# Typed-edge graph network: batch normalisation, neighbour sums over two further hops

A Trainium2 kernel in raw Bass, and a series of changes to it. Each change is traced through the code, then its result is given.

The kernel normalises node features, projects them once per edge type into `typed_table`, and then sums rows over edges for three passes (`k` from 0 to `HOPS`), each pass after the first reading a table that the previous one stored. `pool` gathers table rows into the `RING` slots of `rows`, the Vector engine builds one-hot matrices, the Tensor engine multiplies the two into PSUM, and the Vector engine adds the results into `acc`; the Scalar engine stages and normalises batches, and SP moves nodes and tables. The Vector engine also computes `uneven`, which every engine loads to choose between a plain looped branch (`If`) and a scheduled, unrolled branch (`Else`) for evenly spread edges. The engines are ordered against each other by hand-counted semaphores: counts rise monotonically, and a wait names the total that must have been reached. The helper `Steps` keeps such a count in Python while the program is traced.

## The inputs

The reference program's inputs, by name, type and shape:

~~~text
x: float32 [12500, 128]
src: int32 [212500]
dst: int32 [212500]
edge_type_2: int32 [212500]
L0_gnn_W_data: float32 [128, 128]
L0_gnn_b_data: float32 [128]
L0_gnn_W_control: float32 [128, 128]
L0_gnn_b_control: float32 [128]
L0_gnn_W_self: float32 [128, 128]
L0_gnn_b_self: float32 [128]
~~~

## The kernel

This version passes the check below. Parts that the changes do not touch are left out, as marked.

~~~python
from contextlib import ExitStack
import concourse.bass as bass
from concourse import mybir
P = 128
CHUNKS = 8
GROUP = CHUNKS * P
RING = 4
EARLY = 4
WINDOW = 80
NODE_BLOCKS = 4
BATCH = NODE_BLOCKS * P
PAIR = 2
PAIR_NODES = PAIR * P
MESSAGES = 4
LOADS = 5
EDGE_STEP = 24
TILES_AT_ONCE = 4
STRIP = 12
PER_SET = 12
SETS_PER_BATCH = 12
DENSE_BATCHES = 4
DENSE_SETS = SETS_PER_BATCH * DENSE_BATCHES
PER_BANK = SETS_PER_BATCH // 4
SPLITS = 3
UNIT = 5
UNITS_KEPT = 3
STRIP_START = 12
STRIPS_PER_SLOT = 3
PIECES = ((0, 42), (42, 84), (84, 98))
DENSE_SLOTS = 116
MERGES_PER_SLOT = 12
XIN = 3
MARGIN = 48
DEGREES = 816
FAR = 1 << 20
EPS = 1e-5
HOPS = 2
# ... lines 38 to 40 left out
ALU = mybir.AluOpType
ACT = mybir.ActivationFunctionType
AX_X = mybir.AxisListType.X
ds = bass.ds
class Steps:
    def __init__(self, engine, semaphore):
        self.engine, self.semaphore, self.done = engine, semaphore, 0
    def then_wait(self, instruction):
        instruction.then_inc(self.semaphore, 1)
        self.done += 1
        self.engine.wait_ge(self.semaphore, self.done)
def gnn_kernel(nc, x, src, dst, edge_type, w_data, b_data, w_control, b_control, w_self, b_self, out):
    n_nodes, features = x.shape
# ... lines 54 to 84 left out
    def size_of(group):
        return last_size if group == groups - 1 else CHUNKS
# ... lines 87 to 89 left out
    def expected(group):
        return group * GROUP * n_nodes / n_edges
    def closed_before(group):
        return max(0, int((expected(group) - MARGIN) // BATCH))
# ... lines 94 to 100 left out
    def slot_of_step(step):
        return next(i for i in range(hop_groups) if step_end[i] > step)
# ... lines 103 to 117 left out
    for slot, s in sorted(wanted):
        hop_events.append((max(slot, hop_events[-1][0] + 2 if hop_events else 0), s))
    events = [list(zip(first_slots, range(total))), hop_events, hop_events]
    event_of = [{s: k * total + i for i, (_, s) in enumerate(events[k])} for k in range(HOPS + 1)]
    def rotated_before(group):
        return sum(slot < group for slot in first_slots)
    highest = []
    for g in range(groups):
        top = rotated_before(g) * BATCH + DEGREES - WINDOW
        assert expected(g) + MARGIN <= top
        if g < dense_groups:
            assert expected(g) + MARGIN <= mixed * BATCH - WINDOW - STRIP
            top = min(top, mixed * BATCH - WINDOW - STRIP)
        highest.append(top)
    typed_table = nc.dram_tensor("typed_table", (2 * real_blocks * P, P), F32, kind="Internal").ap()
    tables = [typed_table] + [nc.dram_tensor(f"hop_table{n}", (padded, P), F32, kind="Internal").ap() for n in range(HOPS)]
    parts = [nc.dram_tensor(f"parts{n}", (total * NODE_BLOCKS, P, SPLITS * P), BF16, kind="Internal").ap() for n in range(HOPS)]
    resid = nc.dram_tensor("resid", (padded, P), F32, kind="Internal").ap()
    strips = nc.dram_tensor("strips", (DENSE_SETS, P, real_blocks, set_columns), BF16, kind="Internal").ap()
    base_dram = nc.dram_tensor("base_dram", (1, groups), I32, kind="Internal").ap()
    chunk_dram = nc.dram_tensor("chunk_dram", (1, chunks), I32, kind="Internal").ap()
    with ExitStack() as ctx:
        def sbuf(name, shape, dtype=F32):
            return ctx.enter_context(nc.sbuf_tensor(name, [P, *shape], dtype))
        def semaphore(name):
            return ctx.enter_context(nc.semaphore(name))
        def semaphores(name, n):
            return [semaphore(f"{name}{i}") for i in range(n)]
        acc = sbuf("acc", [padded])
        index = sbuf("index", [chunks], I32)
        local = sbuf("local", [chunks])
# ... lines 149 to 156 left out
        def region(start, size, dtype=F32):
            assert start + size <= big_words
            view = big[:, start:start + size]
            return view if dtype == F32 else view.bitcast(dtype)
# ... lines 161 to 179 left out
        degrees = [region(degree_start + n * DEGREES, DEGREES) for n in range(2)]
        all_degrees = region(0, padded)
        unit_strips = [region(n * unit_words, unit_words, BF16).rearrange("p (c b w) -> p c b w", c=SETS_PER_BATCH, b=UNIT)
                       for n in range(UNITS_KEPT)]
        unit_parts = [region(UNITS_KEPT * unit_words + n * part_words, part_words, BF16).rearrange("p (b f) -> p b f", b=UNIT)
                      for n in range(UNITS_KEPT)]
        dense_sums = region(UNITS_KEPT * (unit_words + part_words), 4 * bank_columns)
        staged = sbuf("staged", [BATCH])
        fresh = sbuf("fresh", [BATCH])
        left = sbuf("left", [BATCH])
        scaled = sbuf("scaled", [2, BATCH])
        xin = sbuf("xin", [XIN, BATCH])
        split = sbuf("split", [2, NODE_BLOCKS, SPLITS, P], BF16)
        zeros = sbuf("zeros", [1])
        one = sbuf("one", [1])
        one_short = sbuf("one_short", [2], BF16)
        identity = sbuf("identity", [P])
        w_types = sbuf("w_types", [2 * P])
        w_own = sbuf("w_own", [P])
        b_types = sbuf("b_types", [2 * P])
        b_own = sbuf("b_own", [1])
        batch_bn = sbuf("batch_bn", [NODE_BLOCKS, 6])
        batch_means = sbuf("batch_means", [NODE_BLOCKS])
        batch_skew = sbuf("batch_skew", [NODE_BLOCKS])
        batch_squares = sbuf("batch_squares", [NODE_BLOCKS])
# ... lines 205 to 232 left out
        def bank(name, n):
            return ctx.enter_context(nc.psum_tensor(name, [P, n, 512], F32))
# ... lines 235 to 239 left out
        weights_in = semaphore("weights_in")
        x_in = semaphores("x_in", LOADS)
        src_in = semaphore("src_in")
        type_in = semaphore("type_in")
        dst_in = semaphore("dst_in")
        padded_x = semaphore("padded_x")
        padded_edges = semaphore("padded_edges")
        filled = semaphore("filled")
        limits_made = semaphore("limits_made")
        iota_made = semaphore("iota_made")
        identity_made = semaphore("identity_made")
        count_made = semaphore("count_made")
        weights_turned = semaphore("weights_turned")
        weights_copied = semaphore("weights_copied")
        x_measured = semaphore("x_measured")
        variance_ready = semaphore("variance_ready")
        spread_ready = semaphore("spread_ready")
        norm_ready = semaphore("norm_ready")
        step = semaphore("step")
        pool_step = semaphore("pool_step")
        h_ready = semaphore("h_ready")
        h_turned = semaphore("h_turned")
        h_copied = semaphore("h_copied")
        typed_summed = semaphore("typed_summed")
        message_ready = semaphore("message_ready")
        message_stored = semaphores("message_stored", MESSAGES)
        own_kept = semaphore("own_kept")
        sources_ready = semaphore("sources_ready")
        dst_ready = semaphore("dst_ready")
        min_ready = semaphore("min_ready")
        min_turned = semaphore("min_turned")
        base_made = semaphore("base_made")
        base_stored = semaphore("base_stored")
        base_in = semaphore("base_in")
        edges_turned = semaphore("edges_turned")
        edges_copied = semaphore("edges_copied")
        worst_ready = semaphore("worst_ready")
        worst_turned = semaphore("worst_turned")
        prepared = semaphore("prepared")
        degrees_cleared = semaphore("degrees_cleared")
        rows_landed = semaphores("rows_landed", RING)
        hot_ready = semaphore("hot_ready")
        summed = semaphore("summed")
        added = semaphore("added")
        index_halved = semaphore("index_halved")
        keys_ready = semaphore("keys_ready")
        strip_hot_ready = semaphore("strip_hot_ready")
        strip_made = semaphore("strip_made")
        strip_kept = semaphore("strip_kept")
        strips_stored = semaphores("strips_stored", 2)
        unit_in = semaphores("unit_in", UNITS_KEPT)
        unit_used = semaphore("unit_used")
        dense_done = semaphore("dense_done")
        dense_kept = semaphore("dense_kept")
        merged = semaphore("merged")
        xin_in = semaphores("xin_in", XIN)
        stage_ready = semaphore("stage_ready")
        acc_cleared = semaphore("acc_cleared")
        stage_turned = semaphore("stage_turned")
        turned_used = semaphore("turned_used")
        degree_cut = semaphore("degree_cut")
        degree_turned = semaphore("degree_turned")
        degree_read = semaphore("degree_read")
        batch_variance = semaphore("batch_variance")
        batch_root = semaphore("batch_root")
        batch_norm = semaphore("batch_norm")
        batch_step = semaphore("batch_step")
        fresh_ready = semaphore("fresh_ready")
        scaled_ready = semaphore("scaled_ready")
        high_ready = semaphore("high_ready")
        left_ready = semaphore("left_ready")
        middle_ready = semaphore("middle_ready")
        split_ready = semaphore("split_ready")
        resid_ready = semaphore("resid_ready")
# ... lines 314 to 317 left out
        rest_index = semaphore("rest_index")
        rest_landed = semaphore("rest_landed")
        rest_hot = semaphore("rest_hot")
        rest_summed = semaphore("rest_summed")
        rest_added = semaphore("rest_added")
        rest_step = semaphore("rest_step")
        rest_done = semaphore("rest_done")
        events_all = (HOPS + 1) * total
        stores = HOPS * total
        def in_blocks(ap, n=NODE_BLOCKS):
            return ap.rearrange("p (b f) -> p b f", b=n)
        def over_features(ap, n):
            return ap[:, 0:n].unsqueeze(2).to_broadcast([P, n, P])
        def held(s):
            return min(NODE_BLOCKS, real_blocks - s * NODE_BLOCKS)
        def counting(n, columns):
            return count_up[:, 0:columns].unsqueeze(1).to_broadcast([P, n, columns])
        def of_batch(table, s):
            return table[s * BATCH:(s + 1) * BATCH, :].rearrange("(b p) f -> p b f", p=P)
        def count_of(n, ring, place):
            return (n - place + ring - 1) // ring if n > place else 0
        def table_need(k):
            return [16 * count_of(k * total, 2, parity) for parity in range(2)]
        def chunks_of_slot(i):
            first = (i - STRIP_START) * STRIPS_PER_SLOT
            return range(max(first, 0), min(max(first + STRIPS_PER_SLOT, 0), dense_chunks))
        assert chunks_of_slot(groups - 2).stop == dense_chunks
        def steps_of_slot(i):
            return range(step_end[i - 1] if i else 0, step_end[i])
        def merges_of_slot(i):
            for q in range(DENSE_BATCHES):
                if merge_start[q] <= i < merge_end[q]:
                    first = (i - merge_start[q]) * MERGES_PER_SLOT
                    return q, range(first, min(first + MERGES_PER_SLOT, batch_chunks))
            return 0, range(0)
        def merged_before(k, i):
            n = (k - 1) * dense_chunks
            for q in range(DENSE_BATCHES):
                n += min(batch_chunks, max(0, i - merge_start[q]) * MERGES_PER_SLOT)
            return n
        def unit_loads(i):
            if i < 0:
                return range(0, UNITS_KEPT)
            last = [v for v in range(UNITS_KEPT, DENSE_BATCHES * units)
                    if slot_of_step(last_step_of_unit(v - UNITS_KEPT)) == i]
            return last
        def last_step_of_unit(v):
            q, u = divmod(v, units)
            return q * real_blocks + min((u + 1) * UNIT, real_blocks) - 1
        def event_at(k, slot):
            for n, (at, s) in enumerate(events[k]):
                if at == slot:
                    return k * total + n, s
            return None
        def slots_of(k):
            return groups if k == 0 else hop_groups
        LAST = 5
# ... lines 375 to 380 left out
        def _(sp):
            def edges(raw, array, landed):
                by_tile = raw.rearrange("p (k e) -> p k e", k=tiles)
                sp.dma_start(by_tile[:, 0:tiles - 1, :],
                             array[0:last_edge].rearrange("(k p e) -> p k e", p=P, e=P)).then_inc(landed, 16)
                if full_rows:
                    sp.dma_start(by_tile[0:full_rows, tiles - 1, :],
                                 array[last_edge:last_edge + full_rows * P].rearrange("(p e) -> p e", e=P)
                                 ).then_inc(landed, 16)
                if odd_edges:
                    sp.dma_start(by_tile[full_rows:full_rows + 1, tiles - 1, 0:odd_edges],
                                 array[n_edges - odd_edges:n_edges].rearrange("(p e) -> p e", p=1)
                                 ).then_inc(landed, 16)
            def nodes(n):
                first, end = n * load, min((n + 1) * load, whole)
                sp.dma_start(in_blocks(x_all[:, first * P:end * P], end - first),
                             x[first * P:end * P, :].rearrange("(b p) f -> p b f", p=P)).then_inc(x_in[n], 16)
                if n == LOADS - 1:
                    sp.dma_start(x_all[0:tail, whole * P:(whole + 1) * P], x[whole * P:n_nodes, :]).then_inc(x_in[n], 16)
# ... lines 400 to 421 left out
            def load_nodes(n, k, s, before):
                place = n % XIN
                if n >= XIN:
                    if n - XIN < stores:
                        sp.wait_ge(resid_stored[place], 16 * count_of(n - XIN + 1, XIN, place))
                    else:
                        sp.wait_ge(scaled_ready, n - XIN + 1)
                if k == 0:
                    first, end = s * NODE_BLOCKS, min((s + 1) * NODE_BLOCKS, whole)
# ... lines 431 to 438 left out
            def store_nodes(n, k, s, splits):
                if k < HOPS:
                    sp.wait_ge(scaled_ready, n + 1)
                    sp.dma_start(of_batch(tables[k + 1], s), in_blocks(scaled[:, n % 2, :])).then_inc(table_stored[n % 2], 16)
                    sp.wait_ge(resid_ready, n + 1)
                    sp.dma_start(of_batch(resid, s), in_blocks(xin[:, n % XIN, :])).then_inc(resid_stored[n % XIN], 16)
                    if splits:
# ... lines 446 to 449 left out
                first, end = s * NODE_BLOCKS, min((s + 1) * NODE_BLOCKS, whole)
                sp.wait_ge(scaled_ready, n + 1)
                sp.dma_start(out[first * P:end * P, :].rearrange("(b p) f -> p b f", p=P),
                             in_blocks(scaled[:, n % 2, 0:(end - first) * P], end - first)).then_inc(out_stored[n % 2], 16)
# ... lines 454 to 456 left out
            def out_all():
                for parity in range(2):
                    of_out = [n for n in range(stores, events_all) if n % 2 == parity]
                    extra = event_of[HOPS][total - 1] % 2 == parity
                    sp.wait_ge(out_stored[parity], 16 * (len(of_out) + extra))
            sp.wait_ge(prepared, 1)
            flag = sp.value_load(uneven[0:1, 0:1], min_val=0, max_val=1)
            with sp.If(flag > 0):
# ... lines 465 to 471 left out
                def store_set(q):
                    sp.wait_ge(strip_kept, len(PIECES) * PER_SET * (q + 1))
                    sp.dma_start(strips[q].rearrange("p b w -> p (b w)"), staging[q % 2].rearrange("p b c w -> p (b c w)")
                                 ).then_inc(strips_stored[q % 2], 16)
# ... lines 476 to 491 left out
                def load_event(k, n, s):
                    load_nodes(n, k, s, event_of[k - 1][s] if k else None)
# ... lines 494 to 515 left out
                            store_nodes(leaving[0], k, leaving[1], k < HOPS)
                        if coming:
                            load_event(k, *coming)
                out_all()
                sp.nop()
        @block.gpsimd
        def _(pool):
            pool.memset(zeros[:, :], 0.0).then_inc(filled, 1)
            pool.memset(one[:, :], 1.0).then_inc(filled, 1)
            pool.memset(one_short[:, :], 1.0).then_inc(filled, 1)
            pool.memset(identity[:, :], 0.0).then_inc(filled, 1)
            pool.iota(iota, pattern=[[1, 512]], base=0, channel_multiplier=0).then_inc(iota_made, 1)
            pool.wait_ge(filled, 4)
            pool.affine_select(out=identity[:, :], in_=identity[:, :], compare_op=ALU.not_equal, fill=1.0,
                               base=0, pattern=[[-1, P]], channel_multiplier=1).then_inc(identity_made, 1)
            pool.memset(acc[:, real_blocks * P:padded], 0.0).then_inc(filled, 1)
            pool.memset(xin[:, :, :], 0.0).then_inc(filled, 1)
            for row, values in ((lowest_row, lowest), (highest_row, highest)):
                first = 0
                for g in range(1, groups + 1):
                    if g == groups or values[g] != values[first]:
                        last = pool.memset(row[0:1, first:g], float(values[first]))
# ... lines 538 to 553 left out
            def gather(o):
                k, group = places[o]
                for c in range(size_of(group)):
                    chunk = group * CHUNKS + c
                    pool.indirect_dma_start(
                        out=rows[:, o % RING, c, :], out_offset=None, in_=tables[k],
                        in_offset=bass.IndirectOffsetOnAxis(ap=index[:, chunk:chunk + 1], axis=0)).then_inc(rows_landed[o % RING], 16)
            for i in range(MESSAGES):
                pool.wait_ge(message_stored[i], 16 * count_of(pairs, MESSAGES, i))
            pool.wait_ge(edges_copied, rounds)
            for o in range(EARLY):
                gather(o)
            pool.wait_ge(prepared, 1)
            flag = pool.value_load(uneven[0:1, 0:1], min_val=0, max_val=1)
            with pool.If(flag > 0):
                for o in range(EARLY):
                    pool.wait_ge(rows_landed[o], landed_by[o])
                for k in range(HOPS + 1):
                    if k:
                        pool.wait_ge(index_halved, 1)
                        for parity in range(2):
                            pool.wait_ge(table_stored[parity], table_need(k)[parity])
                    with pool.Fori(0, groups) as g:
                        uses = g + (k * groups + 1)
                        pool.compute_val(uses)
                        pool.wait_ge(prepared, 1)
                        pool.wait_ge(rest_index, uses)
                        for c in range(CHUNKS):
                            pool.indirect_dma_start(
                                out=rows[:, 0, c, :], out_offset=None, in_=tables[k],
                                in_offset=bass.IndirectOffsetOnAxis(ap=ring_index[:, c:c + 1], axis=0)).then_inc(rest_landed, 16)
                pool.nop()
            with pool.Else():
                for o in range(EARLY, n_places):
                    k, group = places[o]
                    if k and o == first_of[k]:
# ... lines 590 to 595 left out
        def edge_round(i):
            n = i - (EDGE_STEP + 2)
            return n if 0 <= n < 2 * rounds else None
        def tiles_of_round(n):
            first = n % rounds * TILES_AT_ONCE
            return range(first, min(first + TILES_AT_ONCE, tiles))
        @block.scalar
        def _(act):
# ... lines 604 to 610 left out
            def normalise(into, values, scales, biases, n):
                for b in range(n):
                    last = act.activation(into[:, b * P:(b + 1) * P], values[:, b * P:(b + 1) * P], ACT.Relu,
                                          bias=biases[:, b:b + 1], scale=scales[:, b:b + 1])
                return last
            def make_h(i):
                if i >= 2:
                    act.wait_ge(h_turned, i - 1)
                normalise(normed[i % 2], x_all[:, i * PAIR_NODES:(i + 1) * PAIR_NODES], rstd[:, i * PAIR:(i + 1) * PAIR],
                          shift[:, i * PAIR:(i + 1) * PAIR], PAIR).then_inc(h_ready, 1)
            def copy_h(i):
                if i >= 2:
                    act.wait_ge(typed_summed, i - 1)
                act.wait_ge(h_turned, i + 1)
                act.copy(normed_t[i % 2], pair_turned[i % 2]).then_inc(h_copied, 1)
# ... lines 626 to 631 left out
            def stage(n, k, s, adds, merges):
# ... lines 633 to 639 left out
                part = acc[:, s * BATCH:(s + 1) * BATCH]
                act.activation(staged[:, 0:columns], part[:, 0:columns], ACT.Relu if k == 0 else ACT.Copy).then_inc(stage_ready, 1)
                if k < HOPS:
                    act.wait_ge(stage_ready, n + 1)
                    act.copy(part, zeros[:, 0:1].to_broadcast([P, BATCH])).then_inc(acc_cleared, 1)
            def finish(n, k, s, splits):
                if k == 0:
                    act.wait_ge(batch_variance, n + 1)
                    act.activation(batch_spread[:, :, :], batch_spread[:, :, :], ACT.Sqrt).then_inc(batch_root, 1)
                    act.wait_ge(batch_norm, n + 1)
                    if n:
                        act.wait_ge(resid_ready, n)
                    normalise(fresh, xin[:, n % XIN, :], batch_rstd[:, 0, :], batch_shift, held(s)).then_inc(fresh_ready, 1)
                if splits:
                    columns = held(s)
                    act.wait_ge(scaled_ready, n + 1)
                    if n >= 2:
                        act.wait_ge(split_stored[n % 2], 16 * (n // 2))
                    act.copy(split[:, n % 2, 0:columns, 0, :], in_blocks(scaled[:, n % 2, :])[:, 0:columns, :]).then_inc(high_ready, 1)
                    act.wait_ge(left_ready, n + 1)
                    act.copy(split[:, n % 2, 0:columns, 1, :], in_blocks(left[:, :])[:, 0:columns, :]).then_inc(middle_ready, 1)
            act.wait_ge(prepared, 1)
            flag = act.value_load(uneven[0:1, 0:1], min_val=0, max_val=1)
            with act.If(flag > 0):
                for k in range(HOPS + 1):
                    if k:
                        act.wait_ge(index_halved, 1)
                    with act.Fori(0, groups) as g:
                        act.wait_ge(rest_done, g + (k * groups + 1))
                        act.copy(ring_index[:, :], index[:, ds(g * CHUNKS, CHUNKS)]).then_inc(rest_index, 1)
                    act.wait_ge(rest_done, (k + 1) * groups + 1)
                    for s in range(total):
                        stage(k * total + s, k, s, 0, 0)
# ... lines 673 to 675 left out
                def keep_strips(c):
                    q, place = divmod(c, PER_SET)
                    for p, (first, end) in enumerate(PIECES):
                        if place == 0 and p == 0 and q >= 2:
                            act.wait_ge(strips_stored[q % 2], 16 * (q // 2))
                        act.wait_ge(strip_made, len(PIECES) * c + p + 1)
                        act.copy(staging[q % 2][:, first:end, place, :],
                                 wide[:, p, 0:(end - first) * STRIP].rearrange("p (b w) -> p b w", w=STRIP)).then_inc(strip_kept, 1)
                def keep_sums(nth):
                    if nth:
                        act.wait_ge(merged, nth * batch_chunks)
                    for j in range(4):
                        act.wait_ge(dense_done, 4 * nth + j + 1)
                        act.copy(dense_sums[:, j * bank_columns:(j + 1) * bank_columns], wide[:, j, 0:bank_columns]
                                 ).then_inc(dense_kept, 1)
# ... lines 691 to 710 left out
        def _(pe):
# ... lines 712 to 716 left out
            def turn_h(i):
                pe.wait_ge(h_ready, i + 1)
                if i >= 2:
                    pe.wait_ge(h_copied, i - 1)
                for b in range(PAIR):
                    last = pe.transpose(pair_turned[i % 2][:, b * P:(b + 1) * P], normed[i % 2][:, b * P:(b + 1) * P], identity[:, :])
                last.then_inc(h_turned, 1)
            def type_h(i):
                pe.wait_ge(h_copied, i + 1)
                if i >= 2:
                    pe.wait_ge(own_kept, i - 1)
                for b in range(PAIR):
                    pe.matmul(sums_bank[:, i % 2, b * 2 * P:(b + 1) * 2 * P], normed_t[i % 2][:, b * P:(b + 1) * P],
                              w_types[:, :], start=True, stop=True)
                pe.matmul(wide[:, i % 2, 0:PAIR_NODES], w_own[:, :], normed_t[i % 2], start=True, stop=True).then_inc(typed_summed, 1)
            def turn_edges(n):
                if n == 0:
                    pe.wait_ge(sources_ready, 1)
                pe.wait_ge(base_made if n == 0 else edges_copied, 2 if n == 0 else n)
                for t in tiles_of_round(n):
                    raw = raw_type if n < rounds else raw_dst
                    last = pe.transpose(wide[:, 3, t % TILES_AT_ONCE * P:(t % TILES_AT_ONCE + 1) * P],
                                        raw.bitcast(F32)[:, t * P:(t + 1) * P], identity[:, :])
                last.then_inc(edges_turned, 1)
# ... lines 741 to 753 left out
                last = pe.transpose(wide[0:1, 3, n * P:(n + 1) * P], worst[:, n:n + 1], identity[:, :])
            last.then_inc(worst_turned, 1)
            def sums(bank, slot, size, hots, columns):
                for c in range(size):
                    last = pe.matmul(sums_bank[:, bank, 0:columns], rows[:, slot, c, :], hots[:, c, :],
                                     start=(c == 0), stop=(c == size - 1))
                return last
            def count_edges(bank, size, hots, columns):
                for c in range(size):
                    upper = hots[:, c, :].bitcast(BF16).rearrange("p (w t) -> p w t", t=2)[:, :, 1]
                    last = pe.matmul(sums_bank[0:1, bank, P:P + columns], one_short[:, 0:1], upper,
                                     start=(c == 0), stop=(c == size - 1))
                return last
            def finish(n, k, s, counted):
                if k == 0:
                    if counted is None:
                        pe.wait_ge(degree_cut, n + 1)
                    if n:
                        pe.wait_ge(degree_read, n)
                    for b in range(held(s)):
                        row = degrees[s % 2][0:1, b * P:(b + 1) * P] if counted is None else counted[0:1, s * BATCH + b * P:s * BATCH + (b + 1) * P]
                        last = pe.matmul(wide[:, 3, b:b + 1], row, one[0:1, 0:1], start=True, stop=True)
                    last.then_inc(degree_turned, 1)
                pe.wait_ge(stage_ready, n + 1)
                if n:
                    pe.wait_ge(turned_used, n)
                for b in range(held(s)):
                    last = pe.transpose(turned[:, b * P:(b + 1) * P], staged[:, b * P:(b + 1) * P], identity[:, :])
                last.then_inc(stage_turned, 1)
            pe.wait_ge(prepared, 1)
            flag = pe.value_load(uneven[0:1, 0:1], min_val=0, max_val=1)
            with pe.If(flag > 0):
                for k in range(HOPS + 1):
                    with pe.Fori(0, groups) as g:
                        landed = g * (16 * CHUNKS) + (k * groups + 1) * 16 * CHUNKS
                        pe.compute_val(landed)
                        pe.wait_ge(prepared, 1)
                        pe.wait_ge(rest_landed, landed)
                        with pe.Fori(0, real_blocks) as w:
                            pe.wait_ge(rest_hot, g * real_blocks + w + (k * groups * real_blocks + 1))
                            last = sums(0, 0, CHUNKS, wide_hot, P)
                            if k == 0:
                                last = count_edges(0, CHUNKS, wide_hot, P)
                            last.then_inc(rest_summed, 1)
                    pe.wait_ge(rest_done, (k + 1) * groups + 1)
                    for s in range(total):
                        finish(k * total + s, k, s, all_degrees)
# ... lines 801 to 862 left out
        def _(dve):
            chain = Steps(dve, step)
            done = chain.then_wait
            dve.memset(x_all[:, whole * P:real_blocks * P], 0.0).then_inc(padded_x, 1)
            for raw, value in ((raw_src, 0), (raw_type, 0), (raw_dst, FAR)):
# ... lines 868 to 870 left out
            def measure(statistics, values, n):
                for b in range(n):
                    last = dve.bn_stats(statistics[:, b, :], values[:, b * P:(b + 1) * P])
                return last
# ... lines 875 to 896 left out
            def add_biases(i):
                if i >= MESSAGES:
                    dve.wait_ge(message_stored[i % MESSAGES], 16 * (i // MESSAGES))
                dve.wait_ge(typed_summed, i + 1)
                dve.tensor_tensor(in_blocks(messages[i % MESSAGES], PAIR), in_blocks(sums_bank[:, i % 2, :], PAIR), biases, ALU.add
                                  ).then_inc(message_ready, 1)
                dve.tensor_scalar(acc[:, i * PAIR_NODES:(i + 1) * PAIR_NODES], wide[:, i % 2, 0:PAIR_NODES], b_own[:, 0:1], None, ALU.add
                                  ).then_inc(own_kept, 1)
            def find_bases():
                dve.wait_ge(min_turned, 1)
                by_chunk = wide[0:tiles, 3, 0:P]
                done(dve.tensor_reduce(group_min[0:tiles, :], by_chunk.rearrange("k (g c) -> k g c", c=CHUNKS), AX_X, ALU.min))
                dve.tensor_scalar(group_base[0:tiles, :], group_min[0:tiles, :], float(n_nodes - 1), 0.0, ALU.min, ALU.max
                                  ).then_inc(base_made, 1)
                dve.tensor_scalar(chunk_base[0:tiles, :], by_chunk, float(n_nodes - 1), 0.0, ALU.min, ALU.max
                                  ).then_inc(base_made, 1)
# ... lines 913 to 929 left out
            def bases(n):
                return base_all[:, 0:n].unsqueeze(2).to_broadcast([P, n, CHUNKS])
# ... lines 932 to 936 left out
            dve.tensor_reduce(worst[:, 0:1], inside, AX_X, ALU.max)
            done(dve.tensor_tensor(key, key, chunk_all, ALU.subtract))
            dve.tensor_reduce(worst[:, 1:2], key, AX_X, ALU.max).then_inc(worst_ready, 1)
            dve.wait_ge(limits_made, 2)
            below, above = spare_row[0:1, 0:groups], spare_row[0:1, groups:2 * groups]
            dve.tensor_tensor(below, base_row[0:1, :], lowest_row[0:1, :], ALU.subtract)
            done(dve.tensor_tensor(above, highest_row[0:1, :], base_row[0:1, :], ALU.subtract))
            dve.tensor_reduce(checks[0:1, 2:3], below, AX_X, ALU.min)
            done(dve.tensor_reduce(checks[0:1, 3:4], above, AX_X, ALU.min))
            done(dve.tensor_scalar(checks[0:1, 2:4], checks[0:1, 2:4], 0.0, None, ALU.is_lt))
            dve.wait_ge(worst_turned, 1)
            dve.tensor_reduce(checks[0:1, 0:1], wide[0:1, 3, 0:P], AX_X, ALU.max)
            done(dve.tensor_reduce(checks[0:1, 1:2], wide[0:1, 3, P:2 * P], AX_X, ALU.max))
            dve.tensor_scalar(checks[0:1, 0:1], checks[0:1, 0:1], float(WINDOW), None, ALU.is_ge)
            done(dve.tensor_scalar(checks[0:1, 1:2], checks[0:1, 1:2], float(STRIP), None, ALU.is_ge))
            done(dve.tensor_tensor(checks[0:1, 0:2], checks[0:1, 0:2], checks[0:1, 2:4], ALU.max))
            dve.tensor_tensor(uneven[0:1, :], checks[0:1, 0:1], checks[0:1, 1:2], ALU.max).then_inc(prepared, 1)
            dve.wait_ge(filled, 6)
            dve.wait_ge(prepared, 1)
            finish_chain = Steps(dve, batch_step)
            finish_done = finish_chain.then_wait
            def finish(n, k, s, splits):
                blocks = held(s)
                columns = blocks * P
                nodes_in = xin[:, n % XIN, 0:columns]
                factors = inv[:, s * NODE_BLOCKS:s * NODE_BLOCKS + blocks]
                into = scaled[:, n % 2, 0:columns]
                linked_now, spread_now = linked[:, 0:blocks], batch_spread[:, :, 0:blocks]
                def scaled_free():
                    if n - 2 >= stores:
                        dve.wait_ge(out_stored[n % 2], 16 * ((n - 2 - stores) // 2 + 1))
                    elif n >= 2:
                        dve.wait_ge(table_stored[n % 2], 16 * (n // 2))
                if k == 0:
# ... lines 971 to 975 left out
                    dve.wait_ge(stage_turned, n + 1)
                    dve.tensor_tensor(nodes_in, turned[:, 0:columns], nodes_in, ALU.add).then_inc(turned_used, 1)
                    dve.wait_ge(turned_used, n + 1)
                    statistics = batch_bn[:, 0:blocks, :]
# ... lines 980 to 989 left out
                    dve.wait_ge(fresh_ready, n + 1)
                elif k < HOPS:
                    dve.wait_ge(resid_ready, n)
                    dve.wait_ge(stage_turned, n + 1)
                    dve.tensor_tensor(in_blocks(fresh[:, 0:columns], blocks), in_blocks(turned[:, 0:columns], blocks),
                                      over_features(factors, blocks), ALU.mult).then_inc(turned_used, 1)
                    dve.wait_ge(turned_used, n + 1)
                    scaled_free()
                else:
                    if n > stores:
                        dve.wait_ge(scaled_ready, n)
                    else:
                        dve.wait_ge(resid_ready, n)
                    dve.wait_ge(stage_turned, n + 1)
                    dve.tensor_tensor(in_blocks(fresh[:, 0:columns], blocks), in_blocks(turned[:, 0:columns], blocks),
                                      over_features(inv_third[:, s * NODE_BLOCKS:], blocks), ALU.mult).then_inc(turned_used, 1)
                    dve.wait_ge(turned_used, n + 1)
                    dve.wait_ge(xin_in[n % XIN], 16 * (count_of(n + 1, XIN, n % XIN) + (n % XIN == (total - 1) % XIN)))
                    scaled_free()
                    dve.tensor_tensor(into, fresh[:, 0:columns], nodes_in, ALU.add).then_inc(scaled_ready, 1)
                    return
                if splits and n:
                    dve.wait_ge(high_ready, n)
                dve.tensor_tensor(in_blocks(into, blocks), in_blocks(fresh[:, 0:columns], blocks), over_features(factors, blocks), ALU.mult
                                  ).then_inc(scaled_ready, 1)
                if k:
                    dve.wait_ge(xin_in[n % XIN], 16 * (count_of(n + 1, XIN, n % XIN) + (n % XIN == (total - 1) % XIN)))
                dve.scalar_tensor_tensor(out=nodes_in, in0=fresh[:, 0:columns], scalar=1.0 / (HOPS + 1), in1=nodes_in,
                                         op0=ALU.mult, op1=ALU.add).then_inc(resid_ready, 1)
                if splits:
                    high, middle, lowest_part = (split[:, n % 2, 0:blocks, part, :] for part in range(SPLITS))
                    rest = in_blocks(left[:, 0:columns], blocks)
                    dve.wait_ge(high_ready, n + 1)
                    dve.tensor_tensor(rest, in_blocks(into, blocks), high, ALU.subtract).then_inc(left_ready, 1)
                    dve.wait_ge(middle_ready, n + 1)
                    dve.tensor_tensor(lowest_part, rest, middle, ALU.subtract).then_inc(split_ready, 1)
            flag = dve.value_load(uneven[0:1, 0:1], min_val=0, max_val=1)
            with dve.If(flag > 0):
                dve.memset(all_degrees[0:1, :], 0.0).then_inc(rest_done, 1)
                dve.wait_ge(rest_done, 1)
                for k in range(HOPS + 1):
                    if k:
                        dve.wait_ge(acc_cleared, k * total)
                    with dve.Fori(0, groups) as g:
                        steps = g * (real_blocks + 2) + k * groups * (real_blocks + 2)
                        dve.wait_ge(rest_done, g + (k * groups + 1))
                        dve.tensor_copy(window[:, :], base_all[:, ds(g, 1)].to_broadcast([P, CHUNKS])).then_inc(rest_step, 1)
                        dve.wait_ge(rest_step, steps + 1)
                        dve.tensor_tensor(window[:, :], window[:, :], local[:, ds(g * CHUNKS, CHUNKS)], ALU.add).then_inc(rest_step, 1)
                        with dve.Fori(0, real_blocks) as w:
                            nth = g * real_blocks + w + k * groups * real_blocks
                            dve.wait_ge(rest_step, steps + w + 2)
                            dve.tensor_tensor(wide_hot, counting(CHUNKS, P), window[:, :].unsqueeze(2).to_broadcast([P, CHUNKS, P]),
                                              ALU.is_equal).then_inc(rest_hot, 1)
                            dve.wait_ge(rest_hot, nth + 1)
                            dve.tensor_scalar(window[:, :], window[:, :], float(P), None, ALU.subtract).then_inc(rest_step, 1)
                            dve.wait_ge(rest_summed, nth + 1)
                            sums_part = acc[:, ds(w * P, P)]
                            last = dve.tensor_tensor(sums_part, sums_bank[:, 0, 0:P], sums_part, ALU.add)
                            if k == 0:
                                counts_part = all_degrees[0:1, ds(w * P, P)]
                                last = dve.tensor_tensor(counts_part, sums_bank[0:1, 0, P:2 * P], counts_part, ALU.add)
                            last.then_inc(rest_added, 1)
                            dve.wait_ge(rest_added, nth + 1)
                        dve.tensor_copy(worst[:, 0:1], window[:, 0:1]).then_inc(rest_done, 1)
                    if k == 0:
                        dve.tensor_single_scalar(index[:, :], index[:, :], 1, ALU.logical_shift_right).then_inc(index_halved, 1)
                    for s in range(total):
                        finish(k * total + s, k, s, False)
                dve.nop()
            with dve.Else():
                finish_chain.done = 0
                low_rows = low.bitcast(I32)
                done(dve.tensor_single_scalar(low_rows, index[:, 0:dense_chunks], 8, ALU.logical_shift_right))
                done(dve.scalar_tensor_tensor(out=key, in0=low_rows, scalar=float(STRIP), in1=key, op0=ALU.mult, op1=ALU.add))
                done(dve.tensor_scalar(low_rows, index[:, 0:dense_chunks], 1, P - 1, ALU.logical_shift_right, ALU.bitwise_and))
                done(dve.tensor_copy(low, low_rows))
                dve.memset(degrees[0][0:1, :], 0.0)
                done(dve.memset(degrees[1][0:1, :], 0.0))
                def make_hot(o):
                    slot, group = o % RING, places[o][1]
                    if o >= RING:
                        dve.wait_ge(summed, o - RING + 1)
                    dve.tensor_tensor(hot[:, slot, :, :], counting(CHUNKS, WINDOW),
                                      local[:, group * CHUNKS:(group + 1) * CHUNKS].unsqueeze(2).to_broadcast([P, CHUNKS, WINDOW]),
                                      ALU.is_equal).then_inc(hot_ready, 1)
# ... lines 1076 to 1143 left out
_INS = ["x", "src", "dst", "edge_type_2", "L0_gnn_W_data", "L0_gnn_b_data", "L0_gnn_W_control",
        "L0_gnn_b_control", "L0_gnn_W_self", "L0_gnn_b_self"]
def kernel(**inputs):
# ... lines 1147 to 1151 left out
    for name in _INS:
        a = _np.ascontiguousarray(inputs[name])
        arrays[f"in_{name}"] = a
        args.append(nc.dram_tensor(f"in_{name}", a.shape, mybir.dt.from_np(a.dtype), kind="ExternalInput").ap())
    out = nc.dram_tensor("out", arrays["in_x"].shape, F32, kind="ExternalOutput").ap()
# ... lines 1157 to 1160 left out
~~~

## The check

Each version is built for the chip and then run in the instruction-level simulator with its race detector on. The run must end, and the outputs must be finite and agree with the reference within bounds. A version can fail by a data race (a PSUM bank conflict among them), a semaphore race, a deadlock, NaN or inf, wrong values, a read of memory that it has not written, or a refusal by the build. The simulator fills memory that was never written with NaN and refuses most reads of bytes that still belong to an earlier tile.

## Change 1, to the kernel above

~~~diff
--- before.py
+++ after.py
@@ -951,8 +951,7 @@
             done(dve.tensor_scalar(checks[0:1, 1:2], checks[0:1, 1:2], float(STRIP), None, ALU.is_ge))
             done(dve.tensor_tensor(checks[0:1, 0:2], checks[0:1, 0:2], checks[0:1, 2:4], ALU.max))
             dve.tensor_tensor(uneven[0:1, :], checks[0:1, 0:1], checks[0:1, 1:2], ALU.max).then_inc(prepared, 1)
-            dve.wait_ge(filled, 6)
-            dve.wait_ge(prepared, 1)
+            dve.wait_ge(filled, 5)
             finish_chain = Steps(dve, batch_step)
             finish_done = finish_chain.then_wait
             def finish(n, k, s, splits):
~~~

The change lowers the Vector engine's wait on `filled` from 6 to 5 and deletes its wait on `prepared` just after. Two things are to be checked: whether the write of `uneven` is complete before `dve.value_load` reads it, and whether the memset of `xin` on `pool` is complete before any later load or `finish` touches `xin`.

`uneven` is written by `dve.tensor_tensor(uneven[0:1, :], ...)`, whose completion raises `prepared`. The next Vector lines are `dve.wait_ge(filled, 5)` and, behind the definitions, `dve.value_load(uneven[0:1, 0:1], min_val=0, max_val=1)`. The last Vector instruction awaited is the maximum inside `done(...)` on `checks[0:1, 0:2]`, one instruction before the write. `filled` counts `pool` memsets and says nothing about a Vector write.

The Trainium skill, "VectorE: DVE Perf Modes", states that program order on this engine does not make a read after a write safe. The load can take the old bytes of `uneven`, and the Vector engine can then enter another branch than the four engines that wait for `prepared`. This is a data race on `uneven`.

`filled` at 5 counts `zeros`, `one`, `one_short`, `identity` and `acc`; `xin` is the sixth. Its memset stands in `pool` ahead of those of `lowest_row` and `highest_row`, which the Vector engine reads behind `dve.wait_ge(limits_made, 2)`. The fault is the unordered read of `uneven`.

Verdict: it fails with a data race.

Result: the version failed with a data race.

~~~text
RaceCondition: Single-core race (core 0)
READ(uneven) without proper synchronization with prior op WRITE(uneven) which is DVE instruction #240, but this READ is only synchronized with DVE instructions through #239.
Prior Instruction I-41840 : DVE TensorTensor wait:S[step]>=14 out=[dt.int32@uneven_set:[[1, 1], [1, 1]]] in=[dt.float32@checks_set:[[4, 1], [1, 1]], dt.float32@checks_set+1:[[4, 1], [1, 1]]] op=AluOpType.max  update:S[prepared]++1
Current Instruction I-41843 : DVE TensorLoad wait:S[filled]>=5 out=[R[DVE_tmp_load_uneven_41842]] in=[dt.int32@uneven_set:[[1, 1], [1, 1]]] 
~~~

## Change 2, to the kernel above

~~~diff
--- before.py
+++ after.py
@@ -522,10 +522,9 @@
         def _(pool):
             pool.memset(zeros[:, :], 0.0).then_inc(filled, 1)
             pool.memset(one[:, :], 1.0).then_inc(filled, 1)
-            pool.memset(one_short[:, :], 1.0).then_inc(filled, 1)
             pool.memset(identity[:, :], 0.0).then_inc(filled, 1)
             pool.iota(iota, pattern=[[1, 512]], base=0, channel_multiplier=0).then_inc(iota_made, 1)
-            pool.wait_ge(filled, 4)
+            pool.wait_ge(filled, 3)
             pool.affine_select(out=identity[:, :], in_=identity[:, :], compare_op=ALU.not_equal, fill=1.0,
                                base=0, pattern=[[-1, P]], channel_multiplier=1).then_inc(identity_made, 1)
             pool.memset(acc[:, real_blocks * P:padded], 0.0).then_inc(filled, 1)
@@ -760,8 +759,7 @@
                 return last
             def count_edges(bank, size, hots, columns):
                 for c in range(size):
-                    upper = hots[:, c, :].bitcast(BF16).rearrange("p (w t) -> p w t", t=2)[:, :, 1]
-                    last = pe.matmul(sums_bank[0:1, bank, P:P + columns], one_short[:, 0:1], upper,
+                    last = pe.matmul(sums_bank[0:1, bank, P:P + columns], one[:, 0:1], hots[:, c, :],
                                      start=(c == 0), stop=(c == size - 1))
                 return last
             def finish(n, k, s, counted):
@@ -951,7 +949,7 @@
             done(dve.tensor_scalar(checks[0:1, 1:2], checks[0:1, 1:2], float(STRIP), None, ALU.is_ge))
             done(dve.tensor_tensor(checks[0:1, 0:2], checks[0:1, 0:2], checks[0:1, 2:4], ALU.max))
             dve.tensor_tensor(uneven[0:1, :], checks[0:1, 0:1], checks[0:1, 1:2], ALU.max).then_inc(prepared, 1)
-            dve.wait_ge(filled, 6)
+            dve.wait_ge(filled, 5)
             dve.wait_ge(prepared, 1)
             finish_chain = Steps(dve, batch_step)
             finish_done = finish_chain.then_wait
@@ -1032,7 +1030,6 @@
                         dve.wait_ge(acc_cleared, k * total)
                     with dve.Fori(0, groups) as g:
                         steps = g * (real_blocks + 2) + k * groups * (real_blocks + 2)
-                        dve.wait_ge(rest_done, g + (k * groups + 1))
                         dve.tensor_copy(window[:, :], base_all[:, ds(g, 1)].to_broadcast([P, CHUNKS])).then_inc(rest_step, 1)
                         dve.wait_ge(rest_step, steps + 1)
                         dve.tensor_tensor(window[:, :], window[:, :], local[:, ds(g * CHUNKS, CHUNKS)], ALU.add).then_inc(rest_step, 1)
~~~

The change counts edges with `one` and the whole of `hots` instead of `one_short` and a bfloat16 view, drops one memset with its `filled` counts, and removes the `rest_done` wait at the head of a Vector engine loop. Two things are to be checked: whether earlier accesses of `window` are ordered before its next overwrite, and whether the operands of `count_edges` are written and agree in type.

The last `tensor_scalar` on `window` in a trip is followed by an add into `acc` and by `dve.wait_ge(rest_added, nth + 1)`, and then by the copy of `window[:, 0:1]` into `worst`. The Trainium skill, "VectorE: DVE Perf Modes", states that a semaphore or one intervening Vector instruction removes the stale read; here both stand between. The next trip's `tensor_copy` into `window` comes after that copy in a strict FIFO, but no wait on the copy and no drain stands between the two. `rest_step` still gains `real_blocks + 2` per trip, as `steps` counts, and `rest_done` still gains 1. For that pair `window` is not ordered, but the loop stands in the `If` branch, which is not taken for evenly spread edges.

`one` is float32 and set to 1.0. `hots` has 4-byte elements, since its bfloat16 view split each into two, and `sums` already multiplies it with `rows`, which are gathered from F32 tables. A one-hot value is 0 or 1, so the counts are unchanged. The five memsets `zeros`, `one`, `identity`, `acc` and `xin` bring `filled` to 5, and the Vector engine builds `hots` behind that wait, so `one` is written before `count_edges` reads it.

Verdict: it passes the check.

Result: the version passed the check.

## Change 3, to the kernel above

~~~diff
--- before.py
+++ after.py
@@ -574,10 +574,7 @@
                         for parity in range(2):
                             pool.wait_ge(table_stored[parity], table_need(k)[parity])
                     with pool.Fori(0, groups) as g:
-                        uses = g + (k * groups + 1)
-                        pool.compute_val(uses)
-                        pool.wait_ge(prepared, 1)
-                        pool.wait_ge(rest_index, uses)
+                        pool.wait_ge(rest_index, g + (k * groups + 1))
                         for c in range(CHUNKS):
                             pool.indirect_dma_start(
                                 out=rows[:, 0, c, :], out_offset=None, in_=tables[k],
~~~

The change replaces `uses`, its `compute_val` and the `prepared` wait in the `pool` loop by one wait on `rest_index` with the expression written in place. Two things are to be checked: whether that wait compares `rest_index` with the current iteration's `g + (k * groups + 1)`, and whether `ring_index` and `rows[:, 0]` are safe to use once it passes.

`g` is the variable of `pool.Fori(0, groups)`, and an expression over it is lowered to register operations inside the loop body, so it is evaluated in each trip. The Scalar loop uses the same form in `act.wait_ge(rest_done, g + (k * groups + 1))`. `rest_index` gains 1 per Scalar trip and stands at `k * groups + g + 1` after trip g of pass k, which is the number awaited. The deleted `prepared` wait repeats one that `pool` passed before `value_load`, on a count that stays at 1. The comparison is the right one.

The Scalar engine rewrites `ring_index` for trip g + 1 only after the next `rest_done`. The Vector engine gives that count after `rest_summed` for all `real_blocks` steps, and the Tensor engine starts those behind `rest_landed`, which rises by 8 × 16 = 128 per trip. All eight gathers have then read `ring_index`, and all matmuls have read `rows[:, 0]`. The early gathers into the four slots are awaited by `rows_landed[o]` before the loop. Both buffers are free when the wait passes.

Verdict: it passes the check.

Result: the version passed the check.

## Change 4, on top of change 2

This one passes the check and is taken as given; later changes start from it.

~~~diff
--- before.py
+++ after.py
@@ -192,7 +192,6 @@
         split = sbuf("split", [2, NODE_BLOCKS, SPLITS, P], BF16)
         zeros = sbuf("zeros", [1])
         one = sbuf("one", [1])
-        one_short = sbuf("one_short", [2], BF16)
         identity = sbuf("identity", [P])
         w_types = sbuf("w_types", [2 * P])
         w_own = sbuf("w_own", [P])
~~~

## Change 5, on top of change 4

~~~diff
--- before.py
+++ after.py
@@ -1054,7 +1054,6 @@
                         finish(k * total + s, k, s, False)
                 dve.nop()
             with dve.Else():
-                finish_chain.done = 0
                 low_rows = low.bitcast(I32)
                 done(dve.tensor_single_scalar(low_rows, index[:, 0:dense_chunks], 8, ALU.logical_shift_right))
                 done(dve.scalar_tensor_tensor(out=key, in0=low_rows, scalar=float(STRIP), in1=key, op0=ALU.mult, op1=ALU.add))
~~~

The change deletes `finish_chain.done = 0`, so the count kept in Python while the `If` branch is traced carries over into the Vector engine's `Else` branch. Two things are to be checked: whether each `finish_done` wait in the `Else` branch holds its dependent step until the producer is complete, and whether `batch_step` reaches the counts those waits name when only that branch runs.

`then_wait` attaches an increment of `batch_step` to the instruction, adds 1 to `self.done`, and waits for that number. The increments of one chain are made one after another, each behind the wait of the one before. A carried-over count only raises the awaited numbers, so no wait can pass before its own producer is complete. No dependent step starts early.

The `If` branch traces `finish(k * total + s, k, s, False)` for k = 0, 1, 2 and every s, and each `finish_done` in it counts. Let C be `done` after that branch. Its instructions do not execute when `uneven` is 0, so `batch_step` is 0 when `Else` begins. The first `finish_done` there adds 1 and waits for C + 1.

With C at least 1 the count is short by C. The increments that could raise it are issued by the same Vector program behind this wait. The engine stays in `finish` for n = 0, `resid_ready` and `scaled_ready` stay 0, and SP's `sp.wait_ge(scaled_ready, n + 1)` waits with it. No engine can move: a deadlock.

Verdict: it deadlocks.

Result: the version deadlocked.

~~~text
DeadlockException: Deadlock detected!
simulate(): machine quiescent with 29 timeline(s) still parked — deadlock:
  core 0 I-14798: parked on SemWait { wait: SyncWait { sync_type: semaphore, id: 178, ant_name: Some("batch_variance"), wait_mode: sem_ge_imm, wait_value: Some(1), wait_reg: None }, receive_overhead_ns: 8 }
  core 0 I-14800: parked on DeviceAcquire { device: Engine { engine: Activation, component: WAIT_STAGE }, role: OTHER, parts: DeviceParts { mask: 65535, mode: 0 } }
  core 0 I-14801: parked on DeviceAcquire { device: Engine { engine: Activation, component: WAIT_STAGE }, role: OTHER, parts: DeviceParts { mask: 65535, mode: 0 } }
  core 0 I-14802: parked on DeviceAcquire { device: Engine { engine: Activation, component: WAIT_STAGE }, role: OTHER, parts: DeviceParts { mask: 65535, mode: 0 } }
[cut]
~~~
